# A change to a kernel

A Trainium2 kernel in raw Bass. Each change is traced through the code before it is run; then its result is given, and at the end why.

## The inputs

From the reference program:

~~~python
kernel_name = 'mk_xattn_ffn_d2_seqx_r8_640e4c'
~~~

The reference program's inputs, by name, type and shape:

~~~text
x: float32 [2, 256, 512]
ctx_4096: float32 [2, 512, 512]
mask_1x1xSxS2_ff0: float32 [1, 1, 256, 512]
L0_xattn_x1_scale: float32 [1]
L0_xattn_x1_zp: float32 [1]
L0_xattn_x2_scale: float32 [1]
L0_xattn_x2_zp: float32 [1]
L0_ffn_w_gate: float32 [1376, 512]
L0_ffn_w_up: float32 [1376, 512]
L0_ffn_w_down: float32 [512, 1376]
L1_xattn_q_proj_w: float32 [4096, 512]
L1_xattn_k_proj_w: float32 [1024, 512]
L1_xattn_v_proj_w: float32 [1024, 512]
L1_xattn_o_proj_w: float32 [512, 4096]
L1_xattn_q_norm_w: float32 [128]
L1_xattn_k_norm_w: float32 [128]
L1_ffn_router_w: float32 [512, 16]
L1_ffn_router_b: float32 [16]
L1_ffn_router_bias: float32 [16]
L1_ffn_ew1: float32 [16, 512, 128]
L1_ffn_eb1: float32 [16, 128]
L1_ffn_ew2: float32 [16, 512, 128]
L1_ffn_eb2: float32 [16, 128]
L1_ffn_ew3: float32 [16, 128, 512]
L1_ffn_eb3: float32 [16, 512]
L1_ffn_sw1: float32 [512, 256]
L1_ffn_sb1: float32 [256]
L1_ffn_sw2: float32 [512, 256]
L1_ffn_sb2: float32 [256]
L1_ffn_sw3: float32 [256, 512]
L1_ffn_sb3: float32 [512]
~~~

## The kernel

This version passes the check below. Parts that the changes do not touch are left out, as marked.

~~~python
import concourse.bass as bass
from concourse import mybir
from contextlib import ExitStack
F32 = mybir.dt.float32
F16 = mybir.dt.float16
BF16 = mybir.dt.bfloat16
I32 = mybir.dt.int32
U16 = mybir.dt.uint16
ALU = mybir.AluOpType
ACT = mybir.ActivationFunctionType
AX = mybir.AxisListType
P = 128
B, SQ, D = 2, 256, 512
# ... lines 14 to 16 left out
KD = D // P
MT = KV // P
F = 1376
FT = (F + P - 1) // P
QB = 32
NCH = 3 * FT
H, HK, DH = 32, 8, 128
R = H // HK
NE, NS, INTER = 16, 2, 128
EX = NE + NS
EPS = 1e-5
MAGIC = 12582912.0
QMAX = 65535.0
TINY = 1e-12
SX = 16.0
SW = 64.0
SXW = SX * SW
# ... lines 34 to 39 stand in the diff
WS = FT
ER = 3
SC = 6
class Chain:
    def __init__(self, eng, sem):
        self.eng, self.sem, self.n, self.k = eng, sem, 0, 0
    def mark(self, ins):
        ins.then_inc(self.sem, 1)
        self.n, self.k = self.n + 1, self.k + 1
        return self.n
    def link(self, ins):
        self.eng.wait_ge(self.sem, self.mark(ins))
    def wait(self, value):
        self.eng.wait_ge(self.sem, value)
    def loop(self, lo, hi, per, body):
        base, k = self.n, self.k
        with self.eng.Fori(lo, hi) as i:
            self.n = base + (i - lo) * per
            body(i)
            assert self.k - k == per, (self.k - k, per)
        self.n = base + (hi - lo) * per
# ... lines 61 to 64 left out
def plain_loop(eng, lo, hi, body):
    with eng.Fori(lo, hi) as i:
        body(i)
# ... lines 68 to 72 left out
def block_kernel(nc, x, ctx, ctx_t, quant_par, ident_in, ffn_w, kv_w, mask, norm_w, wq, wo,
                 router_w, router_b, moe_w, moe_b, moe_b3, tri_in, out):
    es = ExitStack()
    with es:
        arena = es.enter_context(nc.sbuf_tensor("arena", [P, 204 * 256], F32))
        def carve(kib, shape, dtype=F32):
            n = 1
            for s in shape:
                n *= s
            words = n if dtype in (F32, I32) else n // 2
            start = int(kib * 256)
            v = arena[:, start:start + words]
            if dtype != F32:
                v = v.bitcast(dtype)
            if len(shape) == 2:
                v = v.rearrange("p (a b) -> p a b", a=shape[0])
            if len(shape) == 3:
                v = v.rearrange("p (a b c) -> p a b c", a=shape[0], b=shape[1])
            return v
        xres = carve(0, (NT, D))
        xn = carve(8, (NT, D))
        xt = [carve(16, (KD, TOK), F16), carve(20, (KD, TOK), F16)]
        ct = [carve(24, (KD, KV), F16), carve(32, (KD, KV), F16)]
        kt = carve(40, (2 * HK, KV), F16)
        vv = [carve(72, (MT, HK * DH), F16), carve(88, (MT, HK * DH), F16)]
        ctx_t_raw = carve(88, (KD, KV))
        ctx_raw = carve(150, (MT, D))
# ... lines 100 to 106 stand in the diff
        gate = carve(172, (FT, TOK))
        upq, gateq = carve(150, (FT, TOK), I32), carve(172, (FT, TOK), I32)
# ... lines 109 to 115 stand in the diff
        vf = [carve(182, (2, D)), carve(12, (2, D))]
        sig = carve(12, (2, TOK))
        aq_raw = carve(24, (1, KD * D))
        ao_raw = carve(32, (1, R * D))
        aq = [carve(134, (2, KD * D), F16), carve(142, (2, KD * D), F16)]
        ao = [carve(126, (2, R * D), F16), carve(194, (2, R * D), F16)]
        sc = carve(150, (R, SKV))
        ph = carve(8, (R, 2, D), F16)
        pt = [carve(108, (2 * KD, R * P), F16), carve(158, (2 * KD, R * P), F16)]
        sqa = carve(190, (1, D))
        qn = carve(192, (1, D))
        qt = [carve(116, (R, P), F16), carve(117, (R, P), F16)]
        ot = [carve(118, (R, P), F16), carve(119, (R, P), F16)]
        mk = carve(104, (2, SKV))
        me_raw = carve(172, (ER, 3 * D))
        me = [carve(134, (2, 3 * D), F16), carve(140, (2, 3 * D), F16)]
# ... lines 132 to 134 left out
        ht = [carve(116, (2, TOK), F16), carve(118, (2, TOK), F16)]
# ... lines 136 to 138 left out
        rw = [carve(122.25, (KD, NE), F16), carve(122.375, (KD, NE), F16)]
# ... lines 140 to 152 left out
        ident = small("ident", [P])
# ... lines 154 to 180 left out
        def one(v, i):
            return v[:, bass.ds(i, 1)].squeeze(1) if not isinstance(i, int) else v[:, i]
# ... lines 183 to 185 left out
        def bank(i):
            return one(ps, i)
# ... lines 188 to 194 left out
        def sem(name):
            assert name not in names
            names.add(name)
            return es.enter_context(nc.semaphore(name))
# ... lines 199 to 209 left out
        par_ready = sem("par_ready")
        xn_ready, xt_ps, xt_hi, xt_lo = sem("xn_ready"), sem("xt_ps"), sem("xt_hi"), sem("xt_lo")
        ct_sc, ct_hi, ct_lo, kw_sc, kw_hi, kw_lo = sem("ct_sc"), sem("ct_hi"), sem("ct_lo"), sem("kw_sc"), sem("kw_hi"), sem("kw_lo")
        k_ps, k_sq, k_ms, k_rs, k_nm, k_hi, k_lo = (sem("k_ps"), sem("k_sq"), sem("k_ms"), sem("k_rs"),
# ... lines 214 to 221 stand in the diff
        o_int, o_hi, o_lo, d_ps = sem("o_int"), sem("o_hi"), sem("o_lo"), sem("d_ps")
        h_out, h_var, h_rs, h_nm, h_ps, h_hi, h_lo = (sem("h_out"), sem("h_var"), sem("h_rs"), sem("h_nm"), sem("h_ps"),
                                                      sem("h_hi"), sem("h_lo"))
        aw_sc, aw_hi, aw_lo = sem("aw_sc"), sem("aw_hi"), sem("aw_lo")
# ... lines 226 to 239 left out
        def _(sp):
            sp.dma_start(xres, x).then_inc(in_x, 16)
            for t, s in ((par, quant_par), (ident, ident_in), (nw, norm_w)):
                sp.dma_start(t[:, :], s).then_inc(in_par, 16)
            sp.dma_start(ctx_raw, ctx).then_inc(in_ctx, 16)
            sp.dma_start(ctx_t_raw, ctx_t).then_inc(in_ctt, 16)
            def sp_wait(s, value):
                wait_apart(sp, s, value, (in_x, 16))
            def ring(n):
                if not isinstance(n, int) or n >= 1:
                    sp_wait(in_raw, n * 16)
                if not isinstance(n, int) or n >= RAW:
                    sp_wait(w_deq, n - RAW + 1)
                sp.dma_start(one(raw, n % RAW), one(ffn_w, n)).then_inc(in_raw, 16)
            def kw_load(c):
# ... lines 255 to 268 stand in the diff
                sp.dma_start_transpose(kt[:, 2 * R * c:2 * R * (c + 1), m * P:(m + 1) * P],
                                       ks[:, u % 2].rearrange("p a b -> p (a b)")).then_inc(k_tr[u % 2], 16)
            for u in range(2 * MT - 2):
                turn_k(u)
            sp.wait_ge(k_ps, 2 * MT)
            sp.dma_start(aq_raw[:, 0], wq[0]).then_inc(in_aq, 16)
            turn_k(2 * MT - 2)
            sp.dma_start(ao_raw[:, 0], wo[0]).then_inc(in_ao, 16)
            turn_k(2 * MT - 1)
            sp.wait_ge(d_ps, NT)
            sp.dma_start(mk, mask).then_inc(in_mask, 16)
            sp.dma_start(mb[:, :, :], moe_b).then_inc(in_mp, 16)
            sp.dma_start(b3[0:NE + 1, 0], moe_b3).then_inc(in_mp, 16)
            sp.dma_start(rw_raw, router_w).then_inc(in_mp, 16)
            sp.dma_start(rbb, router_b).then_inc(in_mp, 16)
            sp.dma_start(tri, tri_in).then_inc(in_mp, 16)
            def load_q(g):
                sp_wait(aw_lo, g * 8 - 4)
                src = wq[g] if isinstance(g, int) else wq[bass.ds(g, 1)].squeeze(0)
                sp.dma_start(aq_raw[:, 0], src).then_inc(in_aq, 16)
            def load_o(g):
                sp_wait(aw_lo, g * 8)
                src = wo[g] if isinstance(g, int) else wo[bass.ds(g, 1)].squeeze(0)
                sp.dma_start(ao_raw[:, 0], src).then_inc(in_ao, 16)
            def turn_p(j, s):
# ... lines 294 to 296 left out
                for h in range(R):
                    sp_wait(a_pl, 4 * u + h + 1)
                    sp.dma_start_transpose(pt[s % 2][:, :, h * P:(h + 1) * P],
                                           ph[:, h].rearrange("p a b -> p (a b)")).then_inc(a_tr[h], 16)
            def load_experts(e):
                if e >= 1:
                    sp.wait_ge(in_me, 16 * e)
                sp.dma_start(me_raw[:, e], moe_w[expert_at(e)]).then_inc(in_me, 16)
# ... lines 305 to 328 left out
            plain_loop(sp, 2, HK - 2, four_turns)
# ... lines 330 to 332 left out
            def expert_weights(e):
# ... lines 334 to 336 left out
                src = moe_w[w] if isinstance(w, int) else moe_w[bass.ds(w, 1)].squeeze(0)
                sp.dma_start(one(me_raw, e % ER), src).then_inc(in_me, 16)
            plain_loop(sp, ER, EX - 1, expert_weights)
            expert_weights(EX - 1)
            for t in range(NT):
                sp.wait_ge(m_x, (EX - 1) * NT + t + 1)
                sp.dma_start(out[:, t], xres[:, t]).then_inc(stored, 16)
            sp.wait_ge(stored, 16 * NT)
        @block.gpsimd
        def _(g):
# ... lines 347 to 354 left out
            def ct_low(k):
                g.wait_ge(ct_hi, k + 1)
                g.tensor_tensor(ct[1][:, k], ctx_t_raw[:, k], ct[0][:, k], ALU.subtract).then_inc(ct_lo, 1)
            def kw_scale(c, k):
                if k == 0:
                    g.wait_ge(in_kw, 16 * (c + 1))
                g.tensor_scalar(kw_raw[:, k], kw_raw[:, k], SW, 1.0, ALU.mult, ALU.mult).then_inc(kw_sc, 1)
            def kw_low(c, k):
                g.wait_ge(kw_hi, KD * c + k + 1)
                g.tensor_tensor(kw[1][:, c % 2, k * D:(k + 1) * D], kw_raw[:, k], kw[0][:, c % 2, k * D:(k + 1) * D],
                                ALU.subtract).then_inc(kw_lo, 1)
# ... lines 366 to 370 left out
            def divide(n):
                g.wait_ge(w_inv, n + 1)
                v = one(raw, n % RAW).rearrange("p (a b) -> p a b", b=QB)
                s = one(dsi, n % SC).unsqueeze(2).broadcast_to([P, D // QB, QB])
                g.tensor_tensor(v, v, s, ALU.mult).then_inc(w_div, 1)
            def scale_back(n):
# ... lines 377 to 389 stand in the diff
                g.tensor_tensor(cols(vv[1][:, m], c * D, D), vf[c][:, u % 2], cols(vv[0][:, m], c * D, D),
                                ALU.subtract).then_inc(v_lo, 1)
            def k_pow(u):
                g.wait_ge(k_ms, u + 1)
# ... lines 394 to 396 left out
            def k_low(u):
                g.wait_ge(k_hi, u + 1)
                g.tensor_tensor(ks[:, u % 2, :, DH:2 * DH], quarters(kn0[:, 0]), ks[:, u % 2, :, 0:DH],
                                ALU.subtract).then_inc(k_lo, 1)
# ... lines 401 to 408 left out
            divide(0)
            divide(1)
            v_low(0)
            for k in range(KD):
                kw_scale(1, k)
            divide(2)
            v_low(1)
# ... lines 416 to 463 stand in the diff
            def attention_split(g_, part, half, between=None):
                pieces = []
                for k in (2 * half, 2 * half + 1):
                    src = (aq_raw, ao_raw)[part][:, 0, k * D:(k + 1) * D]
                    lo, hi = (cols(one(w, g_ % 2), k * D, D) for w in ((aq, ao)[part][1], (aq, ao)[part][0]))
                    pieces.append((k, src, lo, hi))
                    if k == 0:
                        wait_apart(g, (in_aq, in_ao)[part], (g_ + 1) * 16, (const_g, 2))
                    g.tensor_scalar(src, src, SW, 1.0, ALU.mult, ALU.mult).then_inc(aw_sc, 1)
                if between:
                    between()
                for k, src, lo, hi in pieces:
                    g.wait_ge(aw_hi, g_ * 8 + part * 4 + k + 1)
                    g.tensor_tensor(lo, src, hi, ALU.subtract).then_inc(aw_lo, 1)
# ... lines 478 to 489 left out
            def attention_step(j, s, split=True):
# ... lines 491 to 493 left out
                elif u + 1 < HK * NT:
# ... lines 495 to 508 left out
            def low_in(e, q):
                g.wait_ge(m_hi_in, e + 1)
                g.tensor_tensor(me[1][:, q, 0:2 * D], one(me_raw, e % ER)[:, 0:2 * D], me[0][:, q, 0:2 * D],
                                ALU.subtract).then_inc(m_lo_in, 1)
            def low_out(e, q):
                g.wait_ge(m_hi_out, e + 1)
                g.tensor_tensor(me[1][:, q, 2 * D:3 * D], one(me_raw, e % ER)[:, 2 * D:3 * D],
                                me[0][:, q, 2 * D:3 * D], ALU.subtract).then_inc(m_lo_out, 1)
# ... lines 517 to 527 left out
            plain_loop(g, 1, EX // 2, expert_turn)
            low_out(EX - 1, 1)
        @block.scalar
        def _(a):
            def copy(out_, in_, scale=1.0, bias=0.0):
                return a.activation(out_, in_, ACT.Copy, scale=scale, bias=bias)
# ... lines 534 to 539 left out
            for k in range(KD):
                copy(ctx_t_raw[:, k], ctx_t_raw[:, k], SX).then_inc(ct_sc, 1)
                a.wait_ge(ct_sc, k + 1)
                copy(ct[0][:, k], ctx_t_raw[:, k]).then_inc(ct_hi, 1)
            def kw_high(c, pieces=range(KD)):
                for k in pieces:
                    a.wait_ge(kw_sc, KD * c + k + 1)
                    if c >= 2:
                        a.wait_ge(v_ps, (c - 1) * MT)
                    copy(kw[0][:, c % 2, k * D:(k + 1) * D], kw_raw[:, k]).then_inc(kw_hi, 1)
            for k in range(KD):
                a.wait_ge(q1t_ps, k + 1)
                copy(q1t[:, k], bank(k).bitcast(BF16)[:, 0:TOK]).then_inc(q1t_ready, 1)
# ... lines 553 to 557 left out
            def hidden_high(n, scale):
                for k in range(KD):
                    a.wait_ge(xt_ps, KD * n + k + 1)
                    copy(xt[0][:, k], hidden_bank(n, k), scale).then_inc(xt_hi, 1)
# ... lines 562 to 573 stand in the diff
                    a.wait_ge(v_lo, u - 1)
                copy(vf[c][:, u % 2], src, 1.0 / SW).then_inc(v_cp, 1)
            def k_square(u):
                a.wait_ge(k_ps, u + 1)
# ... lines 578 to 580 left out
            def k_high(u):
# ... lines 582 to 586 left out
                for h in range(R):
                    ins = copy(kn0[:, 0, h * DH:(h + 1) * DH], key_bank(u)[:, h * DH:(h + 1) * DH],
                               rk[:, u % 2, h:h + 1])
                ins.then_inc(k_nm, 1)
                a.wait_ge(k_nm, u + 1)
# ... lines 592 to 597 stand in the diff
            round_weights(1)
            kw_high(1, [0, 1])
# ... lines 600 to 623 stand in the diff
                    v_out(MT + n // 2 - 1)
                if 3 <= n < 3 + KD:
                    kw_high(2, [n - 3])
            for n in range(FT, 2 * FT):
                tile_turn(n, gate)
                if n in (FT + 1, FT + 3, FT + 5):
                    v_out(MT + 5 + (n - FT) // 2)
                if n >= 2 * FT - KD:
                    kw_high(3, [n - 2 * FT + KD])
            def gate_sigmoid(i):
# ... lines 634 to 636 left out
                copy(s16[:, i % 2], sig[:, i % 2], 65536.0).then_inc(s_y, 1)
            a.wait_ge(par_ready, 3)
            a.wait_ge(v_lo, 2 * MT)
            for i in range(FT):
# ... lines 641 to 648 stand in the diff
                if i % 2 and u < 5:
                    k_square(u)
                elif i % 2 == 0 and u >= 2:
                    k_high(u - 2)
# ... lines 653 to 658 left out
            def attention_high(g_, part, k):
                n = g_ * 8 + part * 4 + k
                a.wait_ge(aw_sc, n + 1)
                copy(cols(one((aq, ao)[part][0], g_ % 2), k * D, D),
                     (aq_raw, ao_raw)[part][:, 0, k * D:(k + 1) * D]).then_inc(aw_hi, 1)
            def out_high(i):
                a.wait_ge(o_int, i + 1)
                copy(one(og[0], i), one(gateq, i), SINT).then_inc(o_hi, 1)
# ... lines 667 to 669 left out
            plain_loop(a, 2, FT, out_high)
# ... lines 671 to 674 left out
            def tile_high(t):
                a.wait_ge(h_ps, t + 1)
                copy(xt[0][:, :, t * P:(t + 1) * P], quarters(bank(6 + t % 2)), SX).then_inc(h_hi, 1)
# ... lines 678 to 680 left out
            def q_high(u):
                a.wait_ge(a_qt, u + 1)
                copy(qt[0], quarters(bank(5)), nws[:, 0:1]).then_inc(a_qh, 1)
            def o_high(u):
                a.wait_ge(a_o, u + 1)
                copy(ot[0], quarters(bank(6)), 1.0 / SP).then_inc(a_oh, 1)
            def p_high(u, h):
# ... lines 688 to 690 left out
                copy(ph[:, h, 0], sc[:, h]).then_inc(a_ph, 1)
# ... lines 692 to 726 left out
            def scale(e):
                wait_apart(a, in_me, (e + 1) * 16, (in_ctt, 16))
                copy(one(me_raw, e % ER), one(me_raw, e % ER), SW).then_inc(m_sc, 1)
            def high_in(e, q):
# ... lines 731 to 733 left out
                copy(me[0][:, q, 0:2 * D], one(me_raw, e % ER)[:, 0:2 * D]).then_inc(m_hi_in, 1)
            def high_out(e, q):
# ... lines 736 to 738 left out
                copy(me[0][:, q, 2 * D:3 * D], one(me_raw, e % ER)[:, 2 * D:3 * D]).then_inc(m_hi_out, 1)
# ... lines 740 to 756 left out
            for t in range(NT):
                a.wait_ge(xe_ps, t + 1)
                copy(xt[0][:, :, t * P:(t + 1) * P], quarters(bank(t)), SX).then_inc(xe_hi, 1)
            a.wait_ge(r_sub, 1)
            a.activation(lg, lg, ACT.Exp).then_inc(r_exp, 1)
            def gates_out():
                a.wait_ge(g_t, 1)
                copy(gt[0:NE + 1, 0], bank(1)[0:NE + 1, :]).then_inc(g_c, 1)
            def expert_step(j, s):
# ... lines 766 to 775 left out
                copy(ht[0][:, q], hv[:, q], 2.0 ** -16).then_inc(m_hh, 1)
# ... lines 777 to 790 left out
        def _(pe):
# ... lines 792 to 797 left out
            for k in range(KD):
                for t in range(NT):
                    mm = pe.transpose(bank(k).bitcast(BF16)[:, t * P:(t + 1) * P], q1[:, t, k * P:(k + 1) * P],
                                      identb[:, :])
                mm.then_inc(q1t_ps, 1)
            pe.wait_ge(const_g, 2)
            for b in range(B):
                pe.wait_ge(q2_ready, b + 1)
                for k in range(KD):
                    mm = pe.matmul(bank(6 + b), ones[:, :], q2[:, b * KD + k], start=k == 0, stop=k == KD - 1)
                mm.then_inc(col_ps, 1)
            pe.wait_ge(q1t_ready, KD)
            for t in range(NT):
                for k in range(KD):
                    mm = pe.matmul(bank(2)[:, t:t + 1], q1t[:, k, t * P:(t + 1) * P], ones[:, 0:1],
                                   start=k == 0, stop=k == KD - 1)
            mm.then_inc(row_ps, 1)
            for t in range(NT):
                for k in range(KD):
                    mm = pe.matmul(bank((4, 5, 0, 1)[t]), q1t[:, k, t * P:(t + 1) * P], q2[:, t // 2 * KD + k],
                                   start=k == 0, stop=k == KD - 1)
                mm.then_inc(x1_ps, 1)
            def spread(k):
                pe.wait_ge(ext_ready, k + 1)
                pe.transpose(bank(7)[0:2, 0:P], ext[:, :], ident[:, :]).then_inc(ext_t, 1)
                pe.wait_ge(row_ready, k + 1)
                pe.matmul(bank(7)[:, P:P + 2], onesf[0:2, :], row2[0:2, 2:4], start=True, stop=True).then_inc(ext_b, 1)
            def hidden_transposes(n):
                pe.wait_ge(xn_ready, n + 1)
                for k in range(KD):
                    for t in range(NT):
                        mm = pe.transpose(hidden_bank(n, k)[:, t * P:(t + 1) * P], xn[:, t, k * P:(k + 1) * P], ident[:, :])
                    mm.then_inc(xt_ps, 1)
            def kv_product(c, m, dst):
                for k in range(KD):
                    lhs = [cols(h[:, k], m * P, P) for h in ct]
                    rhs = [cols(one(h, c), k * D, D) for h in kw]
                    mm = product(dst, lhs, rhs, k == 0, k == KD - 1)
                return mm
# ... lines 837 to 847 stand in the diff
                if u >= KB:
                    pe.wait_ge(k_nm, u - KB + 1)
                kv_product(c, m, key_bank(u)).then_inc(k_ps, 1)
            pe.wait_ge(ct_lo, KD)
            pe.wait_ge(row_terms, 1)
            for u in range(4):
                v_unit(u)
            spread(0)
            for u in range(4, MT - 1):
# ... lines 857 to 908 stand in the diff
            spread(4)
            def down(i, t, first=False, last=False):
                lhs = [cols(one(h, i), t * P, P) for h in og]
                return product(bank(t), lhs, [one(h, i) for h in wf], first, last)
# ... lines 913 to 916 left out
            def down_tile(t):
                for i in range(FT - LATE, FT):
                    pe.wait_ge(o_lo, i + 1)
                    mm = down(i, t, last=i == FT - 1)
                mm.then_inc(d_ps, 1)
            def tile_transposes(t):
                pe.wait_ge(h_nm, t + 1)
                if t >= 2:
                    pe.wait_ge(h_lo, t - 1)
# ... lines 926 to 932 stand in the diff
            pe.wait_ge(k_nm, 2 * MT)
            down_tile(0)
            down_tile(1)
# ... lines 936 to 938 left out
            def q_unit(j, s):
# ... lines 940 to 947 left out
                for k in range(KD):
                    rhs = [cols(one(h, par_), k * D, D) for h in aq]
                    mm = product(bank(4), [h[:, k, t * P:(t + 1) * P] for h in xt], rhs, k == 0, k == KD - 1)
                mm.then_inc(a_q, 1)
            def q_transposes(u):
# ... lines 953 to 955 left out
                for h in range(R):
                    mm = pe.transpose(bank(5)[:, h * P:(h + 1) * P], qn[:, 0, h * P:(h + 1) * P], ident[:, :])
                mm.then_inc(a_qt, 1)
            def scores(j, s):
# ... lines 960 to 964 left out
                for h in range(R):
# ... lines 966 to 969 left out
                    rhs = [cols(one(kt, 2 * (grp) + i), b * SKV, SKV) for i in range(2)]
                    product(bank(h), [w[:, h] for w in qt], rhs, True, True).then_inc(a_s, 1)
            def values(j, s):
# ... lines 973 to 979 left out
                for k in range(KD):
                    lhs = [cols(w[:, b * KD + k], grp * DH, DH) for w in vv]
                    rhs = [pt[s % 2][:, i * KD + k] for i in range(2)]
                    mm = product(bank(6), lhs, rhs, k == 0, k == KD - 1)
                mm.then_inc(a_o, 1)
            def project(j, s):
# ... lines 986 to 991 left out
                for h in range(R):
                    rhs = [cols(one(w, par_), h * D, D) for w in ao]
                    mm = product(bank(7), [w[:, h] for w in ot], rhs, h == 0, h == R - 1)
                mm.then_inc(a_y, 1)
# ... lines 996 to 1020 left out
            def expert_transposes(t):
                pe.wait_ge(xe_ready, t + 1)
                for k in range(KD):
                    mm = pe.transpose(bank(t)[:, k * P:(k + 1) * P], xn[:, t, k * P:(k + 1) * P], ident[:, :])
                mm.then_inc(xe_ps, 1)
            def hidden(e, q, pieces=((0, TOK),)):
# ... lines 1027 to 1029 left out
                for lo, hi in pieces:
                    for i in range(2):
                        if not isinstance(e, int) and i == 1:
                            pe.wait_ge(g_c, 1)
                        for k in range(KD):
                            lhs = [w[:, q, i * D + k * P:i * D + (k + 1) * P] for w in me]
                            mm = product(bank(2 * q + i)[:, lo:hi], lhs, [h[:, k, lo:hi] for h in xt], k == 0, k == KD - 1)
                        if hi == TOK:
                            mm.then_inc(m_h, 1)
            def experts_out(e, q):
# ... lines 1040 to 1047 left out
                for t in range(NT):
                    if biases:
                        pass
                    elif not isinstance(e, int) or e >= 1:
                        pe.wait_ge(m_x, (e - 1) * NT + t + 1)
                    elif t == NT - 1:
# ... lines 1054 to 1066 left out
            for t in range(NT):
                for k in range(KD):
                    for i in range(2):
                        for w in range(2):
                            mm = pe.matmul(bank(7)[:, t * NE:(t + 1) * NE], xt[i][:, k, t * P:(t + 1) * P], rw[w][:, k],
                                           start=k + i + w == 0, stop=k == KD - 1 and i + w == 2)
            mm.then_inc(r_ps, 1)
# ... lines 1074 to 1081 left out
            for t in range(NT):
                mm = pe.transpose(bank(1)[0:NE + 1, t * P:(t + 1) * P], gts[:, t, 1:EX], ident[:, :])
            mm.then_inc(g_t, 1)
# ... lines 1085 to 1090 left out
        def _(v):
            own = Chain(v, own_v)
            def tt(out_, x_, y_, op):
                return v.tensor_tensor(out_, x_, y_, op)
            def ts(out_, x_, s1, o1, s2=None, o2=ALU.bypass):
                return v.tensor_scalar(out_, x_, s1, s2, o1, o2)
            def stt(out_, x_, s_, y_, o1, o2):
                return v.scalar_tensor_tensor(out_, x_, s_, y_, o1, o2)
# ... lines 1099 to 1102 left out
            v.tensor_copy(identb[:, :], ident[:, :]).then_inc(const_v, 1)
            own.link(tt(nws[:, 0:1], nw[:, 0:1], nw[:, 1:2], ALU.mult))
            ts(nws[:, 0:1], nws[:, 0:1], SW / DH ** 0.5, ALU.mult).then_inc(const_v, 1)
            inv1, inv2, w1, w2, s12, c1, c2, k1 = (pc[:, i:i + 1] for i in range(8))
            own.mark(v.reciprocal(pc[:, 0:2], par[:, 0:2]))
            own.mark(ts(pc[:, 2:4], par[:, 2:4], -1.0, ALU.mult, 128.0, ALU.add))
            own.link(tt(s12, par[:, 0:1], par[:, 1:2], ALU.mult))
            own.mark(tt(c1, s12, w1, ALU.mult))
            own.mark(tt(c2, s12, w2, ALU.mult))
# ... lines 1112 to 1115 left out
            def block_maxima(n):
                v.wait_ge(in_raw, 16 * (n + 1))
                src = one(raw, n % RAW).rearrange("p (a b) -> p a b", b=QB)
                return own.mark(v.tensor_reduce(one(dsc, n % SC), src, AX.X, ALU.max, apply_absolute_value=True))
# ... lines 1120 to 1126 stand in the diff
            def block_scales(n):
# ... lines 1128 to 1134 stand in the diff
            own.wait(own.n)
            for t in range(NT):
                own.mark(v.bn_aggr(mv[:, t], st6[:, t]))
            own.wait(own.n)
# ... lines 1139 to 1141 left out
            for t in range(NT):
                own.mark(ts(xn[:, t], xres[:, t], mv[:, t, 0:1], ALU.subtract, rq[:, t:t + 1], ALU.mult))
            own.wait(own.n)
            own.link(ts(flat(xn), flat(xn), par[:, 2:3], ALU.add, MAGIC, ALU.add))
            own.link(ts(flat(xn), flat(xn), MAGIC, ALU.max, MAGIC + 255.0, ALU.min))
            ts(flat(q1), flat(xn), MAGIC + 128.0, ALU.subtract).then_inc(q1_ready, 1)
            for b in range(B):
                half = flat(ctx_raw[:, b * KD:(b + 1) * KD])
                v.wait_ge(ctx_scaled, b + 1)
                own.mark(ts(half, half, MAGIC, ALU.add, MAGIC, ALU.max))
            own.wait(own.n)
            for b in range(B):
                half = flat(ctx_raw[:, b * KD:(b + 1) * KD])
                ts(flat(q2[:, b * KD:(b + 1) * KD]), half, MAGIC + 255.0, ALU.min, MAGIC + 128.0, ALU.subtract)\
                    .then_inc(q2_ready, 1)
            for t in range(NT):
                v.wait_ge(col_ps, t // 2 + 1)
                stt(xres[:, t], bank(6 + t // 2), c1, xres[:, t], ALU.mult, ALU.add).then_inc(col_added, 1)
# ... lines 1160 to 1162 left out
            for t in range(NT):
                v.wait_ge(row_added, t + 1)
                v.wait_ge(x1_ps, t + 1)
                own.link(stt(xres[:, t], bank((4, 5, 0, 1)[t]), s12, xres[:, t], ALU.mult, ALU.add))
# ... lines 1167 to 1169 left out
            for n in range(3):
                block_scales(n)
            def normalise(k):
                v.wait_ge(rstd_ready, k + 1)
                for t in range(NT):
                    i = ts(xn[:, t], xres[:, t], mv[:, t, 0:1], ALU.subtract, rs[:, t:t + 1], ALU.mult)
                    if k != 1 and t == NT - 1:
                        i.then_inc(xn_ready, 1)
                    else:
                        own.mark(i)
            normalise(1)
            own.wait(own.n)
            def extrema(src, col):
                own.mark(v.tensor_reduce(mm2[:, 0, bass.ds(col, 1)], src, AX.X, ALU.max))
                own.mark(v.tensor_reduce(mm2[:, 1, bass.ds(col, 1)], src, AX.X, ALU.min, negate=True))
# ... lines 1185 to 1187 left out
            def parameters(k, n, factor):
# ... lines 1189 to 1191 left out
                ts(row2[0:2, 2:4], ident[0:2, 0:2], row2[0:2, 0:1], ALU.mult).then_inc(row_ready, 1)
# ... lines 1193 to 1195 left out
                own.link(tt(s, ext[:, 0:1], ext[:, 1:2], ALU.add))
                own.link(ts(s, s, 1.0 / QMAX, ALU.mult, TINY, ALU.max))
                own.link(v.reciprocal(inv, s))
                own.mark(ts(s4, s, 4.0, ALU.mult))
                own.mark(ts(yinv, inv, factor, ALU.mult))
                own.link(ts(z, ext[:, 1:2], inv, ALU.mult, MAGIC, ALU.add))
                own.link(ts(z, z, MAGIC + QMAX, ALU.min, MAGIC, ALU.subtract))
                if k == 0:
                    own.link(ts(lo, z, -1.0, ALU.mult, MAGIC, ALU.add))
# ... lines 1205 to 1211 left out
            own.link(ts(flat(xn), flat(xn), aqp[:, 0, 0:1], ALU.mult, MAGIC, ALU.add))
            own.link(clip(flat(xn), 0))
            ts(flat(xn), flat(xn), MAGIC, ALU.subtract, SINT, ALU.mult).then_inc(xn_ready, 1)
            def hidden_low(n, scale):
                for k in range(KD):
                    v.wait_ge(xt_hi, KD * n + k + 1)
                    stt(xt[1][:, k], hidden_bank(n, k), scale, xt[0][:, k], ALU.mult, ALU.subtract).then_inc(xt_lo, 1)
            hidden_low(0, 1.0)
            def k_mean(u):
                v.wait_ge(k_sq, u + 1)
                if u >= 2:
                    v.wait_ge(k_rs, u - 1)
                ms = one(ss, u % 2)
# ... lines 1225 to 1244 stand in the diff
            def up_after(i):
                v.wait_ge(f_cp, i + 1)
                extrema(one(up, i), i)
            def gate_after(i):
# ... lines 1249 to 1258 stand in the diff
                integer(gateq[:, i], gate[:, i], 2).then_inc(g_dq, 1)
            def gated(i):
                v.wait_ge(s_y, i + 1)
                v.tensor_tensor_reduce(gate[:, i], s16[:, i % 2], gateq[:, i], 1.0, -3.0e38, ALU.mult, ALU.max,
                                       mm2[:, 0, i:i + 1]).then_inc(gs_done, 1)
            def least(i, done):
                v.wait_ge(done, i + 1)
# ... lines 1266 to 1280 stand in the diff
                gated(i)
                least(i, gs_done)
            own.wait(own.n)
            parameters(3, FT, aqp[:, 2, 7:8])
            own.link(tt(aqp[:, 3, 7:8], aqp[:, 3, 3:4], aqp[:, 1, 3:4], ALU.mult))
# ... lines 1286 to 1293 left out
            for i in range(FT):
# ... lines 1295 to 1298 left out
                least(i, p_done)
# ... lines 1300 to 1303 left out
            def out_low(i):
                v.wait_ge(o_hi, i + 1)
                stt(og[1][:, i], gateq[:, i], SINT, og[0][:, i], ALU.mult, ALU.subtract).then_inc(o_lo, 1)
# ... lines 1307 to 1313 left out
            def tile_sum(t):
                v.wait_ge(d_ps, t + 1)
                stt(xres[:, t], bank(t), aqp[:, 4, 4:5], xres[:, t], ALU.mult, ALU.add).then_inc(h_out, 1)
# ... lines 1317 to 1320 left out
            def tile_norm(t):
                v.wait_ge(h_rs, t + 1)
                ts(xn[:, t], xres[:, t], mv[:, t, 0:1], ALU.subtract, rs[:, t:t + 1], ALU.mult).then_inc(h_nm, 1)
            def tile_low(t):
                v.wait_ge(h_hi, t + 1)
                piece = [w[:, :, t * P:(t + 1) * P] for w in xt]
                stt(piece[1], quarters(bank(6 + t % 2)), SX, piece[0], ALU.mult, ALU.subtract).then_inc(h_lo, 1)
# ... lines 1328 to 1339 left out
            def q_norm(u):
# ... lines 1341 to 1343 left out
                tt(quarters(qn[:, 0]), quarters(bank(4)), rk[:, 0].unsqueeze(2).broadcast_to([P, R, DH]),
                   ALU.mult).then_inc(a_qn, 1)
            def q_low(u):
                v.wait_ge(a_qh, u + 1)
                stt(qt[1], quarters(bank(5)), nws[:, 0:1], qt[0], ALU.mult, ALU.subtract).then_inc(a_ql, 1)
            def o_low(u):
                v.wait_ge(a_oh, u + 1)
                stt(ot[1], quarters(bank(6)), 1.0 / SP, ot[0], ALU.mult, ALU.subtract).then_inc(a_ol, 1)
            def add_out(j, s):
                t = s % 4
                v.wait_ge(a_y, 4 * j + s + 1)
                stt(xres[:, t], bank(7), 1.0 / SXW, xres[:, t], ALU.mult, ALU.add).then_inc(a_x, 1)
# ... lines 1356 to 1362 left out
            def p_low(u, h):
                v.wait_ge(a_ph, 4 * u + h + 1)
                tt(ph[:, h, 1], sc[:, h], ph[:, h, 0], ALU.subtract).then_inc(a_pl, 1)
# ... lines 1366 to 1405 left out
            own.loop(1, HK - 1, 4, four_steps)
            attention_step(HK - 1, 1)
            v.wait_ge(in_mp, 16 * 5)
            own.mark(ts(flat(mbs[:, :, :]), flat(mb[:, :, :]), SXW, ALU.mult))
            own.mark(ts(b3[0:NE + 1, 0], b3[0:NE + 1, 0], SXW, ALU.mult))
            own.link(ts(flat(rw_raw), flat(rw_raw), SW, ALU.mult))
            v.tensor_copy(flat(rw[0]), flat(rw_raw)).then_inc(r_ws, 1)
            v.wait_ge(r_ws, 1)
            tt(flat(rw[1]), flat(rw_raw), flat(rw[0]), ALU.subtract).then_inc(r_ws, 1)
            attention_step(HK - 1, 2)
            attention_step(HK - 1, 3)
            def stats(lo, hi):
                v.wait_ge(a_x, HK * NT - NT + hi)
                for t in range(lo, hi):
                    own.mark(v.bn_stats(st6[:, t], xres[:, t]))
# ... lines 1421 to 1426 left out
            def expert_norm(k, lo, hi):
                v.wait_ge(rstd_ready, k + 1)
                for t in range(lo, hi):
                    ts(xn[:, t], xres[:, t], mv[:, t, 0:1], ALU.subtract, rs[:, t:t + 1], ALU.mult).then_inc(xe_ready, 1)
            def expert_low(t):
                v.wait_ge(xe_hi, t + 1)
                piece = [w[:, :, t * P:(t + 1) * P] for w in xt]
                stt(piece[1], quarters(bank(t)), SX, piece[0], ALU.mult, ALU.subtract).then_inc(xe_lo, 1)
# ... lines 1435 to 1453 left out
            def expert_hidden(j, s):
                e, q = 2 * j + s, s % 2
                v.wait_ge(m_sg, e + 1)
                stt(hu[:, q], bank(2 * q), mbs[:, 0, bass.ds(expert_at(e), 1)], sg[:, q], ALU.add, ALU.mult).then_inc(m_u, 1)
# ... lines 1458 to 1461 left out
            def expert_step(j, s, hidden_done=False):
# ... lines 1463 to 1466 left out
                stt(ht[1][:, q], hv[:, q], 2.0 ** -16, ht[0][:, q], ALU.mult, ALU.subtract).then_inc(m_hl, 1)
# ... lines 1468 to 1473 left out
            tt(lg, lg, over(lmax, NE), ALU.subtract).then_inc(r_sub, 1)
# ... lines 1475 to 1480 left out
            def ranks(dst, src, n):
# ... lines 1482 to 1484 left out
                low = tri[:, 0:n, 0:n].unsqueeze(1).broadcast_to([P, NT, n, n])
# ... lines 1486 to 1531 left out
def kernel(**inputs):
# ... lines 1533 to 1545 left out
    ident = np.eye(P, dtype=np.float32)
# ... lines 1547 to 1584 left out
~~~

## The check

Each version is built for the chip and then run in the instruction-level simulator with its race detector on. The run must end, and the outputs must be finite and agree with the reference within bounds. A version can fail by a data race, a semaphore race, a deadlock, NaN or inf, wrong values, a read of memory that it has not written, or a refusal by the build. The simulator fills memory that was never written with NaN and refuses most reads of bytes that still belong to an earlier tile.

## Change 1, to the kernel above

~~~diff
--- before.py
+++ after.py
@@ -34,6 +34,7 @@
 SINT = 2.0 ** -8
 SP = 1024.0
 RAW = 4
+DQ = 4
 LATE = 5
 KB = 4
 KW = 4
@@ -100,7 +101,10 @@
         q2 = carve(166, (MT, D), BF16)
         q1 = carve(174, (NT, D), BF16)
         q1t = carve(178, (KD, TOK), BF16)
-        wf = [carve(104, (WS, D), F16), carve(115, (WS, D), F16)]
+        wfx = carve(104, (WS, 2 * D), F16)
+        wf = [wfx[:, :, 0:D], wfx[:, :, D:2 * D]]
+        wt = carve(56, (DQ, 2 * D), F16)
+        deq = carve(64, (DQ, D))
         kw_raw = carve(126, (KD, D))
         kw = [carve(134, (2, KD * D), F16), carve(142, (2, KD * D), F16)]
         up = carve(150, (FT, TOK))
@@ -109,7 +113,6 @@
         s16 = carve(10, (2, TOK), U16)
         og = [carve(150, (FT, TOK), F16), carve(161, (FT, TOK), F16)]
         raw = carve(194, (RAW, D))
-        deq = [carve(202, (D,)), carve(8, (D,))]
         sq0 = carve(16, (2, D))
         ks = carve(20, (2, R, 2 * DH), F16)
         kn0 = carve(126, (1, D))
@@ -214,8 +217,10 @@
                                                     sem("k_nm"), sem("k_hi"), sem("k_lo"))
         k_tr = [sem("k_tr0"), sem("k_tr1")]
         v_ps, v_cp, v_lo = sem("v_ps"), sem("v_cp"), sem("v_lo")
-        w_inv, w_div, w_mag, w_rnd, w_deq, w_t, w_hi, w_lo = (sem("w_inv"), sem("w_div"), sem("w_mag"), sem("w_rnd"), sem("w_deq"),
-                                                       sem("w_t"), sem("w_hi"), sem("w_lo"))
+        w_inv, w_div, w_mag, w_rnd, w_deq, w_hi = (sem("w_inv"), sem("w_div"), sem("w_mag"), sem("w_rnd"), sem("w_deq"),
+                                                   sem("w_hi"))
+        w_lo = [sem("w_lo0"), sem("w_lo1")]
+        w_tr = [sem(f"w_tr{i}") for i in range(DQ)]
         f_ps, f_cp = sem("f_ps"), sem("f_cp")
         u_q, g_dq, s_y, gs_done = sem("u_q"), sem("g_dq"), sem("s_y"), sem("gs_done")
         p_int, p_done = sem("p_int"), sem("p_done")
@@ -255,14 +260,29 @@
                 if c >= 1:
                     sp.wait_ge(kw_lo, KD * c)
                 sp.dma_start(kw_raw, kv_w[(c + 2) % KW]).then_inc(in_kw, 16)
+            def turn_w(n):
+                sp.wait_ge(w_lo[n % 2], n // 2 + 1)
+                if n >= WS:
+                    sp.wait_ge(f_ps, n - WS + 1)
+                sp.dma_start_transpose(wfx[:, n % WS].rearrange("p (a b) -> p a b", b=P),
+                                       wt[:, n % DQ]).then_inc(w_tr[n % DQ], 16)
             kw_load(0)
             for n in range(RAW):
                 ring(n)
             kw_load(1)
+            ring(RAW)
             kw_load(2)
-            plain_loop(sp, RAW, FT + 5, ring)
-            kw_load(3)
-            plain_loop(sp, FT + 5, NCH, ring)
+            for n in range(2):
+                turn_w(n)
+                ring(n + RAW + 1)
+            for n in range(2, NCH):
+                turn_w(n)
+                if n + RAW + 1 < NCH:
+                    ring(n + RAW + 1)
+                if n == FT + 1:
+                    kw_load(3)
+            for i in range(DQ):
+                sp.wait_ge(w_tr[i], 16 * ((NCH - 1 - i) // DQ + 1))
             def turn_k(u):
                 c, m = u // MT, u % MT
                 sp.wait_ge(k_lo, u + 1)
@@ -377,13 +397,20 @@
                 g.wait_ge(w_rnd, n + 1)
                 v = one(raw, n % RAW).rearrange("p (a b) -> p a b", b=QB)
                 s = one(dsc, n % SC).unsqueeze(2).broadcast_to([P, D // QB, QB])
-                if n >= 2:
-                    g.wait_ge(w_t, n - 1)
-                g.tensor_tensor(deq[n % 2].rearrange("p (a b) -> p a b", b=QB), v, s, ALU.mult).then_inc(w_deq, 1)
+                if n >= DQ:
+                    g.wait_ge(w_lo[n % 2], (n - DQ) // 2 + 1)
+                g.tensor_tensor(deq[:, n % DQ].rearrange("p (a b) -> p a b", b=QB), v, s, ALU.mult).then_inc(w_deq, 1)
+            def low(n):
+                g.wait_ge(w_hi, n + 1)
+                g.tensor_tensor(wt[:, n % DQ, D:2 * D], deq[:, n % DQ], wt[:, n % DQ, 0:D], ALU.subtract)\
+                    .then_inc(w_lo[0], 1)
             def weights(n):
-                scale_back(n)
-                if n + 2 < NCH:
-                    divide(n + 2)
+                if n % 2 == 0 and n + 2 < NCH:
+                    low(n + 2)
+                if n + 3 < NCH:
+                    scale_back(n + 3)
+                if n + 4 < NCH:
+                    divide(n + 4)
             def v_low(u):
                 g.wait_ge(v_cp, u + 1)
                 c, m = u // MT, u % MT
@@ -416,48 +443,50 @@
             kw_low(1, 0)
             kw_low(1, 1)
             v_low(2)
+            scale_back(0)
             kw_low(1, 2)
             kw_low(1, 3)
             v_low(3)
-            scale_back(0)
-            for u in range(4, MT - 1):
-                v_low(u)
-            g.wait_ge(xt_ps, KD)
             scale_back(1)
+            v_low(4)
+            v_low(5)
+            low(0)
+            v_low(6)
+            scale_back(2)
             for u in range(MT - 1, MT + 1):
                 v_low(u)
             divide(3)
-            weights(2)
+            weights(0)
             for k in range(KD):
                 kw_scale(2, k)
                 if k < KD - 1:
-                    weights(3 + k)
+                    weights(1 + k)
             for j in range(1, 5):
-                weights(2 * j + 4)
+                weights(2 * j + 2)
                 kw_low(2, j - 1)
-                weights(2 * j + 5)
+                if j < 4:
+                    weights(2 * j + 3)
                 v_low(MT + j)
             for j in range(3):
-                weights(2 * j + 14)
-                weights(2 * j + 15)
+                weights(2 * j + 11)
+                weights(2 * j + 12)
                 v_low(MT + 5 + j)
             for k in range(KD):
-                if k < 3:
-                    weights(20 + k)
+                weights(17 + k)
                 kw_scale(3, k)
-            assert 20 + 3 == 2 * FT + 1
-            weights(2 * FT + 1)
-            weights(2 * FT + 2)
+            assert 17 + KD == 2 * FT - 1
+            weights(2 * FT - 1)
+            weights(2 * FT)
             for k in range(KD):
                 kw_low(3, k)
-            for i in range(2, FT - 1):
-                weights(2 * FT + 1 + i)
-                u = i // 2 - 2
-                if i % 2 == 0 and u >= 0:
+            for i in range(1, FT - 1):
+                weights(2 * FT + i)
+                u = i // 2 - 1
+                if i % 2 and u >= 0:
                     k_pow(u)
                     if u >= 1:
                         k_low(u - 1)
-            for u in range(3, 2 * MT):
+            for u in range(4, 2 * MT):
                 k_pow(u)
                 k_low(u - 1)
             k_low(2 * MT - 1)
@@ -562,12 +591,12 @@
             def round_weights(n):
                 w = one(raw, n % RAW)
                 a.wait_ge(w_div, n + 1)
-                copy(w, w, 1.0, MAGIC).then_inc(w_mag, 1)
+                copy(w, w, SW, MAGIC).then_inc(w_mag, 1)
                 a.wait_ge(w_mag, n + 1)
                 copy(w, w, 1.0, -MAGIC).then_inc(w_rnd, 1)
             def v_out(u):
                 c, m = u // MT, u % MT
-                src = bank(2 + u % 2 if u < MT else 4)
+                src = bank(2 + u % 2)
                 a.wait_ge(v_ps, u + 1)
                 copy(cols(vv[0][:, m], c * D, D), src, 1.0 / SW)
                 if u >= 2:
@@ -592,6 +621,11 @@
                 if u >= 2:
                     a.wait_ge(k_tr[u % 2], 16 * (u // 2))
                 copy(ks[:, u % 2, :, 0:DH], quarters(kn0[:, 0])).then_inc(k_hi, 1)
+            def weight_high(n):
+                a.wait_ge(w_deq, n + 1)
+                if n >= DQ:
+                    a.wait_ge(w_tr[n % DQ], 16 * (n // DQ))
+                copy(wt[:, n % DQ, 0:D], deq[:, n % DQ]).then_inc(w_hi, 1)
             v_out(0)
             round_weights(0)
             v_out(1)
@@ -600,24 +634,22 @@
             v_out(2)
             kw_high(1, [2, 3])
             round_weights(2)
-            for u in range(3, MT - 1):
-                v_out(u)
+            v_out(3)
+            v_out(4)
+            weight_high(0)
+            v_out(5)
+            v_out(6)
             hidden_high(0, 1.0)
+            weight_high(1)
             v_out(MT - 1)
             v_out(MT)
-            def weight_high(n):
-                a.wait_ge(w_t, n + 1)
-                if n >= WS:
-                    a.wait_ge(f_ps, n - WS + 1)
-                copy(wf[0][:, n % WS], bank(2 + n % 2), SW).then_inc(w_hi, 1)
             def tile_out(n, dst):
                 a.wait_ge(f_ps, n + 1)
                 copy(dst[:, n % FT], bank(n % 2), aqp[:, 0, 4:5]).then_inc(f_cp, 1)
             def tile_turn(n, dst):
-                weight_high(n + 1)
+                weight_high(n + 2)
                 round_weights(n + 3)
                 tile_out(n, dst)
-            weight_high(0)
             for n in range(FT):
                 tile_turn(n, up)
                 if n >= 4 and n % 2 == 0:
@@ -641,8 +673,8 @@
                 if i >= 2:
                     a.wait_ge(gs_done, i - 1)
                 gate_sigmoid(i)
-                if i < FT - 1:
-                    weight_high(2 * FT + i + 1)
+                if i < FT - 2:
+                    weight_high(2 * FT + i + 2)
                 if i < FT - 3:
                     round_weights(2 * FT + i + 3)
                 u = i // 2
@@ -837,11 +869,9 @@
             def v_unit(u):
                 c, m = u // MT, u % MT
                 pe.wait_ge(kw_lo, KD * (c + 1))
-                if u >= MT:
-                    pe.wait_ge(v_cp, u)
-                elif u >= 2:
+                if u >= 2:
                     pe.wait_ge(v_cp, u - 1)
-                kv_product(c, m, bank(2 + u % 2 if u < MT else 4)).then_inc(v_ps, 1)
+                kv_product(c, m, bank(2 + u % 2)).then_inc(v_ps, 1)
             def k_unit(u):
                 c, m = u // MT, u % MT
                 pe.wait_ge(kw_lo, KD * (KW // 2 + c + 1))
@@ -857,52 +887,33 @@
                 v_unit(u)
             hidden_transposes(0)
             v_unit(MT - 1)
-            pe.wait_ge(xt_lo, 1)
             v_unit(MT)
-            def weight_transposes(n):
-                pe.wait_ge(w_deq, n + 1)
-                if n >= 2:
-                    pe.wait_ge(w_lo, n - 1)
-                for k in range(4):
-                    mm = pe.transpose(bank(2 + n % 2)[:, k * P:(k + 1) * P], deq[n % 2][:, k * P:(k + 1) * P],
-                                      ident[:, :])
-                mm.then_inc(w_t, 1)
             def tile(base, i, odd):
                 n = base + i
-                pe.wait_ge(w_lo, n + 1)
+                pe.wait_ge(w_tr[n % DQ], 16 * (n // DQ + 1))
                 if not isinstance(n, int) or n >= 2:
                     pe.wait_ge(f_cp, n - 1)
                 for k in range(KD):
                     lhs = [cols(one(h, i), k * P, P) for h in wf]
                     mm = product(bank(odd), lhs, [h[:, k] for h in xt], k == 0, k == KD - 1)
                 mm.then_inc(f_ps, 1)
-            def step(base, i, odd):
-                weight_transposes(base + i + 1)
-                tile(base, i, odd)
             pe.wait_ge(xt_lo, KD)
-            pe.wait_ge(v_cp, MT)
-            weight_transposes(0)
             for i in range(3):
-                step(0, i, i % 2)
+                tile(0, i, i % 2)
             for j in range(1, FT // 2):
                 for i in (2 * j + 1, 2 * j + 2):
-                    step(0, i, i % 2)
+                    tile(0, i, i % 2)
                 v_unit(MT + j)
             spread(1)
             for i in range(FT):
-                step(FT, i, (FT + i) % 2)
+                tile(FT, i, (FT + i) % 2)
                 if i in (1, 3, 5):
                     v_unit(MT + 5 + i // 2)
-            weight_transposes(2 * FT + 1)
             spread(2)
             pe.wait_ge(v_cp, 2 * MT)
             pe.wait_ge(f_cp, 2 * FT)
-            for u in range(5):
-                weight_transposes(2 * FT + 2 + 2 * u)
+            for u in range(6):
                 k_unit(u)
-                if u < 4:
-                    weight_transposes(2 * FT + 3 + 2 * u)
-            k_unit(5)
             spread(3)
             for u in range(6, 2 * MT):
                 k_unit(u)
@@ -926,7 +937,8 @@
                 for k in range(KD):
                     mm = pe.transpose(bank(6 + t % 2)[:, k * P:(k + 1) * P], xn[:, t, k * P:(k + 1) * P], ident[:, :])
                 mm.then_inc(h_ps, 1)
-            pe.wait_ge(w_lo, NCH)
+            for i in range(DQ):
+                pe.wait_ge(w_tr[i], 16 * ((NCH - 1 - i) // DQ + 1))
             pe.wait_ge(k_nm, 2 * MT - 3)
             down_chunk(0, first=True)
             plain_loop(pe, 1, FT - LATE, down_chunk)
@@ -1120,7 +1132,7 @@
             def scales(n, maxima):
                 own.wait(maxima)
                 s = one(dsc, n % SC)
-                return own.mark(ts(s, s, 1.0 / 7.0, ALU.mult, TINY, ALU.max))
+                return own.mark(ts(s, s, SW / 7.0, ALU.mult, SW * TINY, ALU.max))
             def inverse_scales(n, scaled):
                 own.wait(scaled)
                 v.reciprocal(one(dsi, n % SC), one(dsc, n % SC)).then_inc(w_inv, 1)
@@ -1128,7 +1140,7 @@
                 inverse_scales(n, scales(n, block_maxima(n)))
             def weight_low(n):
                 v.wait_ge(w_hi, n + 1)
-                stt(one(wf[1], n % WS), bank(2 + n % 2), SW, one(wf[0], n % WS), ALU.mult, ALU.subtract).then_inc(w_lo, 1)
+                tt(wt[:, n % DQ, D:2 * D], deq[:, n % DQ], wt[:, n % DQ, 0:D], ALU.subtract).then_inc(w_lo[1], 1)
             v.wait_ge(in_x, 16)
             for t in range(NT):
                 own.mark(v.bn_stats(st6[:, t], xres[:, t]))
@@ -1225,20 +1237,23 @@
                 own.link(v.tensor_reduce(ms, quarters(one(sq0, u % 2)), AX.X, ALU.add))
                 ts(ms, ms, 1.0 / (DH * SX * SX), ALU.mult, EPS * SW * SW, ALU.add).then_inc(k_ms, 1)
             def weights(n, between=None):
-                m = block_maxima(n + 3)
-                weight_low(n)
-                m = scales(n + 3, m)
+                if n + 5 < NCH:
+                    m = block_maxima(n + 5)
+                if n % 2 and n + 2 < NCH:
+                    weight_low(n + 2)
+                if n + 5 < NCH:
+                    m = scales(n + 5, m)
                 if between:
                     between()
-                inverse_scales(n + 3, m)
+                if n + 5 < NCH:
+                    inverse_scales(n + 5, m)
             def integer(dst, src, k):
                 return ts(dst, src, aqp[:, k, 0:1], ALU.mult, aqp[:, k, 2:3], ALU.min)
-            def with_tiles(base, after, per):
-                def turn(i):
+            def with_tiles(base, after):
+                weights(base)
+                weights(base + 1)
+                for i in range(2, FT):
                     weights(base + i, lambda: after(i - 2))
-                weights(base + 1)
-                own.loop(2, FT, 2 + per, turn)
-                weights(base + FT)
                 after(FT - 2)
                 after(FT - 1)
                 own.wait(own.n)
@@ -1249,10 +1264,12 @@
                 v.wait_ge(f_cp, FT + i + 1)
                 extrema(one(gate, i), i)
                 integer(one(upq, i), one(up, i), 1).then_inc(u_q, 1)
-            weights(0)
-            with_tiles(0, up_after, 2)
+            weight_low(1)
+            for n in range(3, 5):
+                block_scales(n)
+            with_tiles(0, up_after)
             parameters(1, FT, 1.0)
-            with_tiles(FT, gate_after, 2)
+            with_tiles(FT, gate_after)
             parameters(2, FT, 1.0)
             own.link(ts(aqp[:, 2, 7:8], aqp[:, 2, 3:4], 2.0 ** -16, ALU.mult))
             def gate_front(i):
@@ -1266,15 +1283,12 @@
                 own.mark(v.tensor_reduce(mm2[:, 1, i:i + 1], gate[:, i], AX.X, ALU.min, negate=True))
             for i in range(2):
                 gate_front(i)
-            weights(2 * FT + 1)
+            for i in range(2):
+                weights(2 * FT + i)
             for i in range(2, FT):
                 gate_front(i)
                 gated(i - 2)
-                if i + 3 >= FT:
-                    weight_low(2 * FT + i)
-                    least(i - 2, gs_done)
-                else:
-                    weights(2 * FT + i, lambda: least(i - 2, gs_done))
+                weights(2 * FT + i, lambda: least(i - 2, gs_done))
                 if i % 2 and i >= 3:
                     k_mean(i // 2 - 1)
             for i in (FT - 2, FT - 1):
~~~

### Trace

1. Hunks in order.
 - `DQ = 4`.
 - Carves: `wfx` 104..126 KiB with `wf` as its halves; `wt` 56..64; `deq` 64..72; the old `deq` at 202 and 8 is gone.
 - Semaphores: `w_t` removed, `w_lo` split in two, four `w_tr` added.
 - SP: `turn_w`, the ring unrolled, `kw_load(3)` moved, a wait for all `w_tr`.
 - GpSimd: `scale_back` into four slots, `low`, `weights`, a new order.
 - ACT: `SW` in the rounding, `v_out` on banks 2/3, a new `weight_high`.
 - PE: `v_unit` on banks 2/3, weight transposes gone, `tile` waits on `w_tr`, `k_unit` runs together.
 - DVE: scales times `SW`, `weight_low` for odd n, `weights` looks 5 ahead, own loops unrolled.

2. Constants: FT = 11, NCH = 33, KD = 4, NT = 4. `kt` is 16 rows of KV fp16 in 40..72, so KV = 1024 and MT = 8. `wfx` is 11*1024*2 B = 22 KiB, the old span exactly. `wt` and `deq` are 8 KiB each and lie in the c = 1 half of `kt` (56..72).

3. Can `turn_k` overwrite `wt` or `deq` while they are live? Its c = 1 writes come at u >= 8, and SP first passes `sp.wait_ge(w_tr[i], 16 * ((NCH - 1 - i) // DQ + 1))`. The counts are 9, 8, 8, 8, summing to 33. A finished transpose n implies its `w_lo`, hence both readers of `deq`. Closed. No other printed carve in 40..72 is live earlier.

4. Layout. The transpose takes [128, 1024] fp16 into [128, 8, 128], the same form as `turn_k`. Block a, row p, column q gets in[q, a*128+p]. Blocks 0..3 are the high half and 4..7 the low half, matching `wfx[:, :, 0:D]` and `D:2*D`. The PE transposes gave the same 128-blocks. The Trainium skill (DMA) asks for 2-byte data, HWDGE and an SBUF destination; all hold. All transposes, `turn_k` included, are issued from SP, so there is one stream.

5. Scale. dsc = max(64*m/7, 64*TINY); dsi is its reciprocal; rounding multiplies by 64, then adds MAGIC; `deq` = q*64*m/7. That is the old `SW` times the old `deq`, and 64 is a power of two. Values are preserved.

6. Do two transposes share a `w_tr`? `turn_w(n+4)` needs low(n+4), which needs `w_hi` n+5, and `weight_high(n+4)` waits `w_tr[n % DQ]` for 16*(n//4+1), transpose n fully landed. One is in flight per semaphore, so a partial count cannot pass as a whole one. The same wait protects `wt`. `w_lo[0]` is raised only by GpSimd and `w_lo[1]` only by DVE, with n//2+1 the right count: n = 32 needs 17, the evens 0..32.

7. `deq` slot reuse: `scale_back(n)` waits for (n-4)//2+1 on its parity, so low(n-4) and, through `w_hi`, the ACT read are finished. `wfx` reuse: `turn_w(11)` waits f_ps >= 1, tile 0; `turn_w(32)` waits 22, tile 21. `tile` waits 16*(n//4+1): tile 0 wants 16, tile 21 wants 96 on w_tr[1] (1,5,9,13,17,21). Right.

8. `raw`, `dsc`, `dsi`: DVE `weights(n)` writes slot (n+5)%6, last used by n-1. `block_maxima(n+5)` needs ring(n+5), which waited w_deq >= n+2, so `scale_back(n-1)` and `divide(n-1)` are complete. Closed.

9. Start-up order. SP's ring(4) needs w_deq 1. `scale_back(0)` follows `kw_low(1, 1)`, fed by `kw_load(1)`, which is ahead of ring(4). `kw_load(2)` needs kw_lo 8, next on GpSimd. `turn_w(0)` needs `low(0)`, after `v_low(5)`, fed by ACT `weight_high(0)` and then `v_out(5)`. ACT `hidden_high` needs only xn and PE; DVE reaches it before `weight_low(1)`. `weight_high(1)` needs `scale_back(1)`, already past. `divide(3)` needs `block_scales(3)`, after `weight_low(1)`. No cycle.

10. Steady state, even n. GpSimd `weights(n)` is low(n+2), scale_back(n+3), divide(n+4). Low wants ACT turn n; scale_back wants `round_weights(n+3)` of turn n, which wants divide(n+3) of weights(n-1). divide(n+4) wants DVE weights(n-1), whose `weight_low(n+1)` wants ACT turn n-1, fed by scale_back(n+1) in weights(n-2). Everything points backwards. DVE's ring(n+4) follows turn_w(n-1), whose low half comes from weights(n-3) on either engine.

11. `kw_load(3)` after `turn_w(12)` waits kw_lo 12, from `kw_low(2, 3)` after `weights(10)`; that needs at most ring(14), while ring(17) is already issued. `kw_scale(3, 0)` follows `weights(17)`, and ACT wants it after turn 18. The order holds; the assert is 21 == 21. GpSimd calls cover 0..31 once each.

12. Third matrix: can SP's new wait before `turn_k` block the engines that feed it? ACT first needs `k_tr` in `k_high(2)`, at i = 8, after `weight_high(32)` in that iteration. `low(32)` is in GpSimd `weights(30)`, i = 8, before `k_low(2)` at i = 9. `weight_low(31)` is in DVE `weights(29)`, i = 7. Earlier GpSimd stops are `k_low(0)` at i = 5 and `k_low(1)` at i = 7, fed by ACT i = 4 and 6; neither needs `k_tr`. `scale_back(32)` at i = 7 wants `round_weights(32)`, ACT i = 7, whose `divide(32)` is in `weights(28)`. `k_pow(2)` wants `k_mean(2)`, DVE i = 7, after weights(29). All 33 transposes complete.

13. The junction at weights(22): low(24) and scale_back(25) wait on ACT i = 0, which needs par_ready 3, from DVE `parameters(2)` and PE `spread(2)`. `spread(2)` precedes every `k_unit`, so the `kw_low(3, k)` queued behind weights(22) is not needed there. DVE `weights(23)` wants `weight_high(25)`, ACT i = 1, whose sigmoid needs `gate_front(1)`, issued earlier. Closed.

14. PSUM: `v_unit(8)` now writes bank 2 after v_cp >= 7, meaning `v_out(6)` has read it; in general v_cp >= u-1 covers u-2. The removed `pe.wait_ge(xt_lo, 1)` guarded bank 4, no longer written there; the removed `v_cp, MT` wait guarded banks 2/3 for the dropped transposes. Tiles stay on 0 and 1, spread on 7 after `xt_lo`. Before `k_unit`, v_cp 16 and f_cp 22 are waited. `key_bank` is left out, but its KB wait on `k_nm` is unchanged.

15. `v_out` chain: `v_out(11)` at n = 8 wants v_low(9), after weights(5); `v_out(14)` at n = 14 wants v_low(12), after weights(10), before the weights that need turn 14. `v_out(15)` at n = 16 wants v_low(13), after weights(12). Ordered.

16. The removed GpSimd wait on `xt_ps` guarded the old `deq` at 8 KiB, over `xn`. Now `deq` is at 64, so nothing is exposed. `vf[1]` (12..16) is still written after `hidden_high` on ACT.

17. Legality: GpSimd `low` touches SBUF only; DVE `weight_low` has two SBUF inputs at partition 0. With n+5 >= 33 the name `m` is neither set nor used. `Chain` values in `with_tiles` are now plain integers. The four extra semaphores cannot be totalled from the printed lines.

18. No printed fault. The riskiest new access is the reuse of the c = 1 half of `kt`, closed by SP's wait on all four `w_tr`; the riskiest wait is that same one, closed by `weight_high(32)` preceding `k_high(2)`. The forecast is a pass, with the remaining doubt on unseen lines.

Verdict before the run: it passes the check (chance of passing: 84 in 100).

### Result

The version passed the check. It also gave the right result on a Trainium2 chip.

## Why change 1 passed

A near version failed with a semaphore race:

~~~text
SemaphoreRace: Activation (I-1964) waits for semaphore $166 w_tr0 >= 240, which can be met by SP (I-234) (incremented it to 240) and also by SP (I-240) (incremented it to 256): on hardware the wait may pass after either.
~~~

From that version to this one:

~~~diff
--- before.py
+++ after.py
@@ -220,5 +220,6 @@
         w_inv, w_div, w_mag, w_rnd, w_deq, w_hi = (sem("w_inv"), sem("w_div"), sem("w_mag"), sem("w_rnd"), sem("w_deq"),
                                                    sem("w_hi"))
-        w_lo, w_tr = [sem("w_lo0"), sem("w_lo1")], [sem("w_tr0"), sem("w_tr1")]
+        w_lo = [sem("w_lo0"), sem("w_lo1")]
+        w_tr = [sem(f"w_tr{i}") for i in range(DQ)]
         f_ps, f_cp = sem("f_ps"), sem("f_cp")
         u_q, g_dq, s_y, gs_done = sem("u_q"), sem("g_dq"), sem("s_y"), sem("gs_done")
@@ -265,5 +266,5 @@
                     sp.wait_ge(f_ps, n - WS + 1)
                 sp.dma_start_transpose(wfx[:, n % WS].rearrange("p (a b) -> p a b", b=P),
-                                       wt[:, n % DQ]).then_inc(w_tr[n % 2], 16)
+                                       wt[:, n % DQ]).then_inc(w_tr[n % DQ], 16)
             kw_load(0)
             for n in range(RAW):
@@ -281,6 +282,6 @@
                 if n == FT + 1:
                     kw_load(3)
-            for i in range(2):
-                sp.wait_ge(w_tr[i], 16 * ((NCH + 1 - i) // 2))
+            for i in range(DQ):
+                sp.wait_ge(w_tr[i], 16 * ((NCH - 1 - i) // DQ + 1))
             def turn_k(u):
                 c, m = u // MT, u % MT
@@ -624,5 +625,5 @@
                 a.wait_ge(w_deq, n + 1)
                 if n >= DQ:
-                    a.wait_ge(w_tr[n % 2], 16 * ((n - DQ) // 2 + 1))
+                    a.wait_ge(w_tr[n % DQ], 16 * (n // DQ))
                 copy(wt[:, n % DQ, 0:D], deq[:, n % DQ]).then_inc(w_hi, 1)
             v_out(0)
@@ -890,5 +891,5 @@
             def tile(base, i, odd):
                 n = base + i
-                pe.wait_ge(w_tr[n % 2], 16 * (n // 2 + 1))
+                pe.wait_ge(w_tr[n % DQ], 16 * (n // DQ + 1))
                 if not isinstance(n, int) or n >= 2:
                     pe.wait_ge(f_cp, n - 1)
@@ -937,6 +938,6 @@
                     mm = pe.transpose(bank(6 + t % 2)[:, k * P:(k + 1) * P], xn[:, t, k * P:(k + 1) * P], ident[:, :])
                 mm.then_inc(h_ps, 1)
-            for i in range(2):
-                pe.wait_ge(w_tr[i], 16 * ((NCH + 1 - i) // 2))
+            for i in range(DQ):
+                pe.wait_ge(w_tr[i], 16 * ((NCH - 1 - i) // DQ + 1))
             pe.wait_ge(k_nm, 2 * MT - 3)
             down_chunk(0, first=True)
~~~

The place most easily broken is the reuse of `wt`, where ACT must know that one particular transpose has landed. In the near version even transposes shared `w_tr[n % 2]`. `weight_high(32)` waited for 16*((32-4)//2+1) = 240, the 15th even transpose, number 28. `turn_w(30)` was held through `f_ps` (20, tile 19), which does not wait for transpose 28, and through `low(30)` and `weight_high(30)`, whose wait was 16*14 = 224, transpose 26. Transposes 28 and 30 could thus be in flight together, which is the message's pair: SP to 240 and SP to 256.

The rule is in the message and in the Trainium skill's DMA page: two DMAs in flight on one semaphore can fill each other's count, since each engine posts its own +1. The page asks for one semaphore per in-flight slot.

Here `then_inc(w_tr[n % DQ], 16)` gives each `wt` slot its own. `turn_w(n+4)` needs the low half of n+4, which waits on `w_hi`, which follows `a.wait_ge(w_tr[n % DQ], 16 * (n // DQ))` in `weight_high(n+4)`. That wait is met only when transpose n has fully landed, so one transpose per semaphore is in flight. For n = 32 ACT waits for 128 on `w_tr[0]`, the eight transposes 0, 4, ..., 28. PE's `tile` wait counts the same way.

The trace in hindsight. The forecast was right. Step 6 decided it: it asked whether two transposes share a `w_tr` and closed it with `weight_high(n+4)`'s wait, the line whose two-semaphore form failed in the near run. Step 14 says "spread on 7 after `xt_lo`"; `spread(0)` stands before `hidden_transposes(0)`, so this holds only from `spread(1)` on. The recounted figures agree: 9, 8, 8, 8 summing to 33, 17 even lows, 96 for tile 21, GpSimd `weights` 0..31. Step 14's reading of bank 4 rests on the left-out `hidden_bank`, and `key_bank` is left out too. Step 18 ranks the `kt` reuse riskiest, while the near version failed at step 6's place. The result settles step 17's open semaphore total and the doubt on unseen lines for this run.

To carry over. When DMA transposes run through a ring of buffers and their completions gate reuse, check which earlier transpose each issue has waited for; if two on one semaphore can be in flight, a count that leaves one of them out cannot name which landed, so give each slot its own.
